# Two-layer deformable convolution block with residual, written as three hand-synchronised phases over all five engines

A Trainium2 kernel in raw Bass, reviewed for correctness before it was run.

## The reference

~~~python
import numpy as np
import jax
import jax.numpy as jnp
def _softmax(x, axis=-1):
    return jax.nn.softmax(x, axis=axis)
def _gelu(x):
    return jax.nn.gelu(x, approximate=True)
def _silu(x):
    return jax.nn.silu(x)
def _sigmoid(x):
    return jax.nn.sigmoid(x)
def _layernorm(x, axis=-1, eps=1e-5):
    m = jnp.mean(x, axis=axis, keepdims=True)
    v = jnp.var(x, axis=axis, keepdims=True)
    return (x - m) / jnp.sqrt(v + eps)
def _scatter_add(tgt, idx, src, axis=0):
    return tgt.at[idx].add(src)
def _segment_sum(src, seg, n):
    return jax.ops.segment_sum(src, seg, n)
kernel_name = 'mk_conv_seq_d1_conv_nchw512_ab5a8a'
def setup_inputs(seed: int = 0):
    np.random.seed(seed)
    _w = jnp.asarray
    def _rec_inputs():
        import jax
        import jax.numpy as jnp
        _gk = jax.random.key(seed)
        x = -0.0001905 + 0.9999 * jax.random.normal(jax.random.fold_in(_gk, 1), (8, 512, 52, 52), jnp.float32)
        return x
    x = _rec_inputs()
    def _L0_conv_setup():
        import jax, jax.numpy as jnp
        import numpy as np
        from jax import lax
        EPS = 1e-05
        SLOPE = 0.1
        def _bilinear(img, y, x):
            N, C, H, W = img.shape
            y0f = jnp.floor(y)
            x0f = jnp.floor(x)
            wy1 = y - y0f
            wx1 = x - x0f
            wy0 = 1.0 - wy1
            wx0 = 1.0 - wx1
            y0 = y0f.astype(jnp.int32)
            x0 = x0f.astype(jnp.int32)
            def gather(yi, xi):
                valid = ((yi >= 0) & (yi < H) & (xi >= 0) & (xi < W)).astype(img.dtype)
                yc = jnp.clip(yi, 0, H - 1)
                xc = jnp.clip(xi, 0, W - 1)
                g = jax.vmap(lambda im, yy, xx: im[:, yy, xx])(img, yc, xc)
                return g * valid[:, None]
            return gather(y0, x0) * (wy0 * wx0)[:, None] + gather(y0, x0 + 1) * (wy0 * wx1)[:, None] + gather(y0 + 1, x0) * (wy1 * wx0)[:, None] + gather(y0 + 1, x0 + 1) * (wy1 * wx1)[:, None]
        def _dcnv2(x, w_off, b_off, w, b, k, pad):
            N, C, H, W = x.shape
            P = k * k
            om = lax.conv_general_dilated(x, w_off, (1, 1), [(pad, pad), (pad, pad)])
            om = om + b_off[None, :, None, None]
            oy, ox = (om[:, :P], om[:, P:2 * P])
            mask = jax.nn.sigmoid(om[:, 2 * P:])
            ki, kj = jnp.meshgrid(jnp.arange(k), jnp.arange(k), indexing='ij')
            base_y = (jnp.arange(H)[None, :, None] + (ki.reshape(P) - pad)[:, None, None]).astype(x.dtype)
            base_x = (jnp.arange(W)[None, None, :] + (kj.reshape(P) - pad)[:, None, None]).astype(x.dtype)
            sy = oy + base_y[None]
            sx = ox + base_x[None]
            val = _bilinear(x, sy, sx) * mask[:, None]
            out = jnp.einsum('ncphw,ocp->nohw', val, w.reshape(w.shape[0], C, P))
            return out + b[None, :, None, None]
        def _bn_lrelu(x, g, b, m, v):
            s = (g / jnp.sqrt(v + EPS))[None, :, None, None]
            y = (x - m[None, :, None, None]) * s + b[None, :, None, None]
            return jnp.where(y > 0, y, SLOPE * y)
        key = jax.random.key(seed)
        ks = jax.random.split(key, 16)
        N, C, H, W = (8, 512, 52, 52)
        Ch = C // 2
        f = jnp.float32
        x = jax.random.normal(ks[0], (N, C, H, W), f)
        w_off1 = jax.random.normal(ks[1], (3, C, 1, 1), f) * 0.01
        b_off1 = jnp.zeros((3,), f)
        w1 = jax.random.normal(ks[2], (Ch, C, 1, 1), f) * (1.0 / np.sqrt(C))
        b1 = jax.random.normal(ks[3], (Ch,), f) * 0.01
        g1 = 1.0 + 0.1 * jax.random.normal(ks[4], (Ch,), f)
        bb1 = 0.1 * jax.random.normal(ks[5], (Ch,), f)
        m1 = 0.1 * jax.random.normal(ks[6], (Ch,), f)
        v1 = 0.5 + jax.random.uniform(ks[7], (Ch,), f)
        w_off2 = jax.random.normal(ks[8], (27, Ch, 3, 3), f) * 0.01
        b_off2 = jnp.zeros((27,), f)
        w2 = jax.random.normal(ks[9], (C, Ch, 3, 3), f) * (1.0 / np.sqrt(Ch * 9))
        b2 = jax.random.normal(ks[10], (C,), f) * 0.01
        g2 = 1.0 + 0.1 * jax.random.normal(ks[11], (C,), f)
        bb2 = 0.1 * jax.random.normal(ks[12], (C,), f)
        m2 = 0.1 * jax.random.normal(ks[13], (C,), f)
        v2 = 0.5 + jax.random.uniform(ks[14], (C,), f)
        return dict(x=x, w_off1=w_off1, b_off1=b_off1, w1=w1, b1=b1, g1=g1, bb1=bb1, m1=m1, v1=v1, w_off2=w_off2, b_off2=b_off2, w2=w2, b2=b2, g2=g2, bb2=bb2, m2=m2, v2=v2)
    _L0_conv_all = _L0_conv_setup()
    _L0_conv_in = {k: v for k, v in _L0_conv_all.items() if k in ('w_off1', 'b_off1', 'w1', 'b1', 'g1', 'bb1', 'm1', 'v1', 'w_off2', 'b_off2', 'w2', 'b2', 'g2', 'bb2', 'm2', 'v2', )}
    del _L0_conv_all
    return {
        "x": x,
        "L0_conv_w_off1": _L0_conv_in["w_off1"],
        "L0_conv_b_off1": _L0_conv_in["b_off1"],
        "L0_conv_w1": _L0_conv_in["w1"],
        "L0_conv_b1": _L0_conv_in["b1"],
        "L0_conv_g1": _L0_conv_in["g1"],
        "L0_conv_bb1": _L0_conv_in["bb1"],
        "L0_conv_m1": _L0_conv_in["m1"],
        "L0_conv_v1": _L0_conv_in["v1"],
        "L0_conv_w_off2": _L0_conv_in["w_off2"],
        "L0_conv_b_off2": _L0_conv_in["b_off2"],
        "L0_conv_w2": _L0_conv_in["w2"],
        "L0_conv_b2": _L0_conv_in["b2"],
        "L0_conv_g2": _L0_conv_in["g2"],
        "L0_conv_bb2": _L0_conv_in["bb2"],
        "L0_conv_m2": _L0_conv_in["m2"],
        "L0_conv_v2": _L0_conv_in["v2"],
    }
def reference(x, L0_conv_w_off1, L0_conv_b_off1, L0_conv_w1, L0_conv_b1, L0_conv_g1, L0_conv_bb1, L0_conv_m1, L0_conv_v1, L0_conv_w_off2, L0_conv_b_off2, L0_conv_w2, L0_conv_b2, L0_conv_g2, L0_conv_bb2, L0_conv_m2, L0_conv_v2):
    import jax
    import jax.numpy as jnp
    def _L0_conv_ref(x, w_off1, b_off1, w1, b1, g1, bb1, m1, v1, w_off2, b_off2, w2, b2, g2, bb2, m2, v2):
        import jax, jax.numpy as jnp
        import numpy as np
        from jax import lax
        EPS = 1e-05
        SLOPE = 0.1
        def _bilinear(img, y, x):
            N, C, H, W = img.shape
            y0f = jnp.floor(y)
            x0f = jnp.floor(x)
            wy1 = y - y0f
            wx1 = x - x0f
            wy0 = 1.0 - wy1
            wx0 = 1.0 - wx1
            y0 = y0f.astype(jnp.int32)
            x0 = x0f.astype(jnp.int32)
            def gather(yi, xi):
                valid = ((yi >= 0) & (yi < H) & (xi >= 0) & (xi < W)).astype(img.dtype)
                yc = jnp.clip(yi, 0, H - 1)
                xc = jnp.clip(xi, 0, W - 1)
                g = jax.vmap(lambda im, yy, xx: im[:, yy, xx])(img, yc, xc)
                return g * valid[:, None]
            return gather(y0, x0) * (wy0 * wx0)[:, None] + gather(y0, x0 + 1) * (wy0 * wx1)[:, None] + gather(y0 + 1, x0) * (wy1 * wx0)[:, None] + gather(y0 + 1, x0 + 1) * (wy1 * wx1)[:, None]
        def _dcnv2(x, w_off, b_off, w, b, k, pad):
            N, C, H, W = x.shape
            P = k * k
            om = lax.conv_general_dilated(x, w_off, (1, 1), [(pad, pad), (pad, pad)])
            om = om + b_off[None, :, None, None]
            oy, ox = (om[:, :P], om[:, P:2 * P])
            mask = jax.nn.sigmoid(om[:, 2 * P:])
            ki, kj = jnp.meshgrid(jnp.arange(k), jnp.arange(k), indexing='ij')
            base_y = (jnp.arange(H)[None, :, None] + (ki.reshape(P) - pad)[:, None, None]).astype(x.dtype)
            base_x = (jnp.arange(W)[None, None, :] + (kj.reshape(P) - pad)[:, None, None]).astype(x.dtype)
            sy = oy + base_y[None]
            sx = ox + base_x[None]
            val = _bilinear(x, sy, sx) * mask[:, None]
            out = jnp.einsum('ncphw,ocp->nohw', val, w.reshape(w.shape[0], C, P))
            return out + b[None, :, None, None]
        def _bn_lrelu(x, g, b, m, v):
            s = (g / jnp.sqrt(v + EPS))[None, :, None, None]
            y = (x - m[None, :, None, None]) * s + b[None, :, None, None]
            return jnp.where(y > 0, y, SLOPE * y)
        h = _bn_lrelu(_dcnv2(x, w_off1, b_off1, w1, b1, 1, 0), g1, bb1, m1, v1)
        h = _bn_lrelu(_dcnv2(h, w_off2, b_off2, w2, b2, 3, 1), g2, bb2, m2, v2)
        return x + h
    def _gn(v, G=32, eps=1e-5):
        B_, C_, H_, W_ = v.shape
        g = v.reshape(B_, G, C_ // G, H_, W_)
        m = jnp.mean(g, axis=(2, 3, 4), keepdims=True)
        s = jnp.var(g, axis=(2, 3, 4), keepdims=True)
        return ((g - m) / jnp.sqrt(s + eps)).reshape(v.shape)
    def _ln_c(v, eps=1e-6):
        m = jnp.mean(v, axis=1, keepdims=True)
        s = jnp.var(v, axis=1, keepdims=True)
        return (v - m) / jnp.sqrt(s + eps)
    def _ln_t(v, eps=1e-5):
        m = jnp.mean(v, axis=-1, keepdims=True)
        s = jnp.var(v, axis=-1, keepdims=True)
        return (v - m) / jnp.sqrt(s + eps)
    def _to_tokens(v):
        B_, C_, H_, W_ = v.shape
        return v.reshape(B_, C_, H_ * W_).transpose(0, 2, 1)
    def _from_tokens(t, like):
        B_, C_, H_, W_ = like.shape
        return t.transpose(0, 2, 1).reshape(B_, C_, H_, W_)
    x = _L0_conv_ref(x, L0_conv_w_off1, L0_conv_b_off1, L0_conv_w1, L0_conv_b1, L0_conv_g1, L0_conv_bb1, L0_conv_m1, L0_conv_v1, L0_conv_w_off2, L0_conv_b_off2, L0_conv_w2, L0_conv_b2, L0_conv_g2, L0_conv_bb2, L0_conv_m2, L0_conv_v2)
    return x
_drawn_inputs = setup_inputs
def setup_inputs(seed=0):
    import zlib
    import numpy as np
    out = dict(_drawn_inputs(seed))
    spreads = {'L0_conv_b_off1': (0.0, 0.557), 'L0_conv_b_off2': (0.0, 0.668)}
    factors = {'L0_conv_b1': 8.0,
     'L0_conv_g1': 5.959,
     'L0_conv_v1': 3.916,
     'L0_conv_w_off2': 3.509,
     'L0_conv_b2': 7.004,
     'L0_conv_g2': 4.165,
     'L0_conv_v2': 3.048}
    for name, (base, spread) in spreads.items():
        noise = np.random.default_rng([zlib.crc32(name.encode()), seed]).standard_normal(out[name].shape)
        drawn = base * np.exp(spread * noise) if base else spread * noise
        out[name] = jnp.asarray(drawn.astype(out[name].dtype))
    for name, factor in factors.items():
        out[name] = (out[name] * factor).astype(out[name].dtype)
    return out
~~~

## The kernel

A first version; none has passed the check yet.

The kernel computes both modulated deformable convolutions, with folded batch norm, leaky ReLU and the residual, on one core. Phase 1 applies the 1x1 weights before sampling and writes a DRAM table whose rows pair each pixel with the one below, so one gathered run holds four bilinear corners. Phase 2 samples layer 1, forms the 3x3 offsets from transposed activations and plans layer 2. Phase 3 gathers nine taps per tile, multiplies with split hi/lo f32r operands, turns the result back to channel-major and adds x.

~~~python
from contextlib import ExitStack
import numpy as np
import concourse.bass as bass
from concourse import mybir
N_IMAGES, C_OUT, HEIGHT, WIDTH = 8, 512, 52, 52
C_MID = C_OUT // 2
IMAGE = HEIGHT * WIDTH
P = 128
PIXELS = N_IMAGES * IMAGE
TILES = PIXELS // P
CHUNK = 13
CHUNKS = TILES // CHUNK
CHUNK_PX = CHUNK * P
TAPS = 9
GROUP = 3
GROUPS = TAPS // GROUP
TABLE_ROWS = PIXELS + WIDTH
EPS, SLOPE = 1e-5, 0.1
ROUND = 1.5 * 2.0**23
HALVES = ((0, 7), (7, 6))
SLOTS = 7
TAIL = 2 * P
def pixel_constants():
    g = np.arange(PIXELS)
    y, x, first = g % IMAGE // WIDTH, g % WIDTH, g // IMAGE * IMAGE + WIDTH
    where = np.zeros((TILES + 1, P, 3), np.float32)
    where[0, :, 2] = WIDTH
    where[1:] = np.stack([y, x, first], -1).reshape(TILES, P, 3)
    inside = np.zeros((TILES + 1, P, TAPS), np.float32)
    for k in range(TAPS):
        ty, tx = y + k // 3 - 1, x + k % 3 - 1
        inside[1:, :, k] = ((ty >= 0) & (ty < HEIGHT) & (tx >= 0) & (tx < WIDTH)).reshape(TILES, P)
    shift = np.array([[k // 3 - 1 for k in range(TAPS)] + [k % 3 - 1 for k in range(TAPS)]], np.float32)
    return where.transpose(1, 0, 2).copy(), inside.transpose(1, 0, 2).copy(), shift
def pieces(first, count):
    end = (first // IMAGE + 1) * IMAGE
    cut = end - first if first < end < first + count else count // 2
    return [((first + o) // IMAGE, (first + o) % IMAGE, o, n) for o, n in ((0, cut), (cut, count - cut))]
def deformable_kernel(nc, x, w1, norm1, w_off2, w2, norm2, b_off1, b_off2, where, inside, shift,
                      identity, out):
    f32, f32r = mybir.dt.float32, mybir.dt.float32r
    u32, u16 = mybir.dt.uint32, mybir.dt.uint16
    ALU, ACT, AX = mybir.AluOpType, mybir.ActivationFunctionType, mybir.AxisListType
    ds = bass.ds
    table1 = nc.dram_tensor("table1", [TABLE_ROWS, 2 * C_MID], f32, kind="Internal").ap()
    table2 = nc.dram_tensor("table2", [TABLE_ROWS, 2 * C_MID], f32, kind="Internal").ap()
    KT1 = C_OUT // P
    KT2 = C_MID // P
    N1 = C_MID + 3
    N_OFF = 3 * TAPS
    SLABS = TAPS * KT2
    NORMS = 5
    with ExitStack() as ctx:
        def sb(name, shape, dt=f32):
            return ctx.enter_context(nc.sbuf_tensor(name, shape, dt))
        def ps(name, cols):
            return ctx.enter_context(nc.psum_tensor(name, [P, cols], f32))
        def sem(name):
            return ctx.enter_context(nc.semaphore(name))
        w2_hi = sb("w2_hi", [P, SLABS, C_OUT], f32r)
        w2_lo = sb("w2_lo", [P, SLABS, C_OUT], f32r)
        val_hi = sb("val_hi", [P, GROUPS, GROUP * C_MID], f32r)
        val_lo = sb("val_lo", [P, GROUPS, GROUP * C_MID], f32r)
        weights2 = sb("weights2", [P, 4, (TILES + 1) * TAPS])
        index2 = sb("index2", [P, (TILES + 1) * TAPS], u16)
        bias2 = sb("bias2", [P, C_OUT])
        ident = sb("ident", [P, P])
        boff1 = sb("boff1", [P, 3])
        boff2 = sb("boff2", [P, N_OFF])
        shifts = sb("shifts", [P, 2 * TAPS])
        row_cur = sb("row_cur", [P, 16], u32)
        area_a = sb("area_a", [P, KT1 * CHUNK_PX + KT1 * N1])
        x_sb = area_a[:, 0:KT1 * CHUNK_PX].rearrange("p (k n) -> p k n", k=KT1)
        w1_sb = area_a[:, KT1 * CHUNK_PX:].rearrange("p (k n) -> p k n", k=KT1)
        HT = TAIL + CHUNK_PX + 64
        h_stage = area_a[:, 0:CHUNK * C_MID].rearrange("p (t c) -> p t c", t=CHUNK)
        h_t = area_a[:, CHUNK * C_MID:CHUNK * C_MID + KT2 * HT].rearrange("p (k n) -> p k n", k=KT2)
        stage = x_sb
        area_b = sb("area_b", [P, TAPS * 4 * C_MID])
        HALF_SLABS = SLABS // 2
        w2_raw = area_b[:, 0:HALF_SLABS * C_OUT].rearrange("p (s n) -> p s n", s=HALF_SLABS)
        at = HALF_SLABS * C_OUT
        norm1_sb = area_b[:, at:at + NORMS * C_MID].rearrange("p (v n) -> p v n", v=NORMS)
        at += NORMS * C_MID
        norm2_sb = area_b[:, at:at + NORMS * C_OUT].rearrange("p (v n) -> p v n", v=NORMS)
        gather1 = area_b[:, 0:SLOTS * 4 * C_MID].rearrange("p (s q c) -> p s q c", s=SLOTS, q=4)
        at = SLOTS * 4 * C_MID
        inside_sb = area_b[:, at:at + (TILES + 1) * TAPS].rearrange("p (t k) -> p t k", k=TAPS)
        gather2 = area_b[:, :].rearrange("p (s q c) -> p s q c", s=TAPS, q=4)
        y_stage = weights2[:, :, :].rearrange("p q n -> p (q n)")[:, 0:CHUNK * N1]\
            .rearrange("p (t c) -> p t c", t=CHUNK)
        C_SIZE = 4050
        area_c = sb("area_c", [P, C_SIZE])
        at = 0
        def part(n):
            nonlocal at
            at += n
            assert at <= C_SIZE, at
            return area_c[:, at - n:at]
        woff_sb = part(KT2 * TAPS * N_OFF).rearrange("p (k n) -> p k n", k=KT2)
        weights1 = part(4 * TILES).rearrange("p (q t) -> p q t", q=4)
        index1 = part(TILES)
        bias1 = part(C_MID)
        where_sb = part((TILES + 1) * 3).rearrange("p (t v) -> p t v", v=3)
        om = part(CHUNK * N_OFF).rearrange("p (t n) -> p t n", t=CHUNK)
        spot = part(CHUNK * 2 * TAPS)
        corner = part(CHUNK * 2 * TAPS)
        near = part(CHUNK * 2 * TAPS)
        far = part(CHUNK * 2 * TAPS)
        gate = part(CHUNK * TAPS)
        prod = far_y = part(TAPS * N_OFF)
        at = 0
        val = part(TAPS * C_MID).rearrange("p (g k c) -> p g k c", g=GROUPS, k=GROUP)
        acc_sb = part(C_OUT)
        z_sb = part(C_OUT)
        z_act = part(C_OUT)
        h_pre = val_tmp = sb("h_pre", [P, 2, C_MID])
        psum_t = ps("psum_t", GROUPS * 1024)
        psum_acc = ps("psum_acc", 512)
        psum_out = ps("psum_out", 512)
        gather_cleared = sem("gather_cleared")
        def group_t(g):
            return psum_t[:, 1024 * g:1024 * g + GROUP * C_MID]
        def sample_plan(dve, link, gate_ready, om_ready, tiles, k, raw, slot, base, wts, rows,
                        gate_count):
            n = tiles * 2 * k
            o = om[:, 0:tiles, 0:3 * k]
            def two(t):
                return t[:, 0:n].rearrange("p (t v) -> p t v", t=tiles)
            def axis(t, a):
                return two(t)[:, :, a * k:(a + 1) * k]
            b_off = (boff1 if k == 1 else boff2)[:, 0:3 * k]
            yx = where_sb[:, ds(slot, tiles), 0:2]
            first = where_sb[:, ds(slot, tiles), 2:3]
            m = gate[:, 0:tiles * k].rearrange("p (t k) -> p t k", k=k)
            nc.vector.tensor_tensor(o, raw, b_off.unsqueeze(1).to_broadcast([P, tiles, 3 * k]), ALU.add)\
                .then_inc(om_ready, 1)
            dve.wait_ge(om_ready, gate_count + 1)
            if k == 1:
                link(nc.vector.tensor_tensor(two(spot), o[:, :, 0:2], yx, ALU.add))
            else:
                for a in range(2):
                    last = nc.vector.tensor_tensor(
                        axis(spot, a), yx[:, :, a:a + 1].to_broadcast([P, tiles, k]),
                        shifts[:, a * k:(a + 1) * k].unsqueeze(1).to_broadcast([P, tiles, k]), ALU.add)
                link(last)
                link(nc.vector.tensor_tensor(two(spot), o[:, :, 0:2 * k], two(spot), ALU.add))
            link(nc.vector.tensor_scalar(two(corner), two(spot), 0.0, float(HEIGHT - 1), ALU.max, ALU.min))
            link(nc.vector.tensor_scalar(two(corner), two(corner), -0.5, ROUND, ALU.add, ALU.add))
            link(nc.vector.tensor_scalar(two(corner), two(corner), ROUND, None, ALU.subtract))
            link(nc.vector.tensor_tensor(two(spot), two(spot), two(corner), ALU.subtract))
            link(nc.vector.tensor_scalar(two(near), two(spot), -1.0, 1.0, ALU.mult, ALU.add))
            link(nc.vector.scalar_tensor_tensor(out=two(near), in0=two(spot), scalar=1.0, in1=two(near),
                                                op0=ALU.add, op1=ALU.min))
            link(nc.vector.tensor_scalar(two(far), two(spot), -1.0, 2.0, ALU.mult, ALU.add))
            link(nc.vector.scalar_tensor_tensor(out=two(far), in0=two(far), scalar=0.0, in1=two(spot),
                                                op0=ALU.max, op1=ALU.min))
            dve.wait_ge(gate_ready, gate_count)
            for t in (near, far):
                last = nc.vector.scalar_tensor_tensor(out=axis(t, 0), in0=axis(t, 0), scalar=0.0, in1=m,
                                                      op0=ALU.max, op1=ALU.mult)
            link(last)
            for q, (ty, tx) in enumerate(((near, near), (far, near), (near, far), (far, far))):
                nc.vector.scalar_tensor_tensor(
                    out=wts[:, q, base].rearrange("p (t k) -> p t k", k=k), in0=axis(tx, 1), scalar=0.0,
                    in1=axis(ty, 0), op0=ALU.max, op1=ALU.mult)
            link(nc.vector.scalar_tensor_tensor(out=axis(spot, 0), in0=axis(corner, 0), scalar=float(WIDTH),
                                                in1=axis(corner, 1), op0=ALU.mult, op1=ALU.add))
            link(nc.vector.tensor_tensor(rows[:, base].rearrange("p (t k) -> p t k", k=k), axis(spot, 0),
                                         first.to_broadcast([P, tiles, k]), ALU.add))
        def linker(dve, done):
            count = [0]
            def link(ins):
                count[0] += 1
                ins.then_inc(done, 1)
                dve.wait_ge(done, count[0])
            return link, count
        def table_writes(eng, table, source, c, half, written):
            j, n = HALVES[half]
            for row, col in ((WIDTH, 0), (0, C_MID)):
                dst = table[ds(c * CHUNK_PX + row + j * P, n * P), col:col + C_MID]
                eng.dma_start(dst.rearrange("(t p) c -> p t c", p=P), source[:, j:j + n, 0:C_MID])\
                    .then_inc(written, 16)
        with ExitStack() as phase:
            def sem(name):
                return phase.enter_context(nc.semaphore(name))
            const_loaded = sem("const_loaded")
            x_loaded = [sem("x_loaded_a"), sem("x_loaded_b")]
            raw_loaded = [sem("raw_loaded_a"), sem("raw_loaded_b")]
            x_used = sem("x_used")
            y_copied = sem("y_copied")
            table_written = [sem("table_written_a"), sem("table_written_b")]
            root_ready = sem("root_ready")
            var_ready = sem("var_ready")
            edge_cleared = sem("edge_cleared")
            edge_written = sem("edge_written")
            w1_scaled = sem("w1_scaled")
            w2_split = sem("w2_split")
            om_ready = sem("om_ready")
            gate_ready = sem("gate_ready")
            chain = sem("chain")
            setup = sem("setup")
            block = phase.enter_context(nc.Block())
            CONSTS = 10
            def y_bank(j):
                b = j % 7
                return psum_acc[:, 0:N1] if b == 6 else psum_t[:, 512 * b:512 * b + N1]
            @block.sync
            def _(sp):
                sp.dma_start(w1_sb, w1.rearrange("(k p) n -> p k n", p=P)).then_inc(const_loaded, 16)
                sp.dma_start(norm1_sb, norm1.unsqueeze(0).to_broadcast([P, NORMS, C_MID]))\
                    .then_inc(const_loaded, 16)
                for c in range(CHUNKS):
                    for half, (j, n) in enumerate(HALVES):
                        if c:
                            sp.wait_ge(x_used, CHUNK * (c - 1) + j + n)
                        for image, px, o, count in pieces(c * CHUNK_PX + j * P, n * P):
                            sp.dma_start(x_sb[:, :, j * P + o:j * P + o + count],
                                         x[image].rearrange("(k p) n -> p k n", p=P)[:, :, px:px + count])\
                                .then_inc(x_loaded[half], 16)
                    if c == 0:
                        for dst, src in (
                            (norm2_sb, norm2.unsqueeze(0).to_broadcast([P, NORMS, C_OUT])),
                            (boff1[:, :], b_off1.to_broadcast([P, 3])),
                            (boff2[:, :], b_off2.to_broadcast([P, N_OFF])),
                            (shifts[:, :], shift.to_broadcast([P, 2 * TAPS])),
                            (ident[:, :], identity),
                            (where_sb, where),
                        ):
                            sp.dma_start(dst, src).then_inc(const_loaded, 16)
                        for k in range(KT2):
                            sp.dma_start(woff_sb[:, k, :].rearrange("p (t n) -> p t n", t=TAPS),
                                         w_off2[:, k * P:(k + 1) * P, :].rearrange("t p n -> p t n"))\
                                .then_inc(const_loaded, 16)
            @block.gpsimd
            def _(pool):
                nc.gpsimd.memset(h_pre[:, 0, :], 0.0).then_inc(edge_cleared, 1)
                pool.wait_ge(edge_cleared, 1)
                for table in (table1, table2):
                    for row, col in ((0, 0), (PIXELS, C_MID)):
                        pool.dma_start(table[row:row + WIDTH, col:col + C_MID], h_pre[0:WIDTH, 0, :])\
                            .then_inc(edge_written, 16)
                for part_no in range(2):
                    if part_no:
                        pool.wait_ge(w2_split, HALF_SLABS)
                    pool.dma_start(w2_raw, w2[part_no * HALF_SLABS * P:(part_no + 1) * HALF_SLABS * P, :]
                                   .rearrange("(s p) n -> p s n", p=P)).then_inc(raw_loaded[part_no], 16)
                pool.wait_ge(edge_written, 64)
            @block.tensor
            def _(pe):
                pe.wait_ge(w1_scaled, 1)
                with pe.Fori(0, CHUNKS) as c:
                    for half, (j0, n) in enumerate(HALVES):
                        pe.wait_ge(x_loaded[half], (c + 1) * 32)
                        for j in range(j0, j0 + n):
                            pe.wait_ge(y_copied, c * CHUNK + j + 1)
                            for k in range(KT1):
                                last = nc.tensor.matmul(y_bank(j),
                                                        x_sb[:, k, j * P:(j + 1) * P], w1_sb[:, k, :],
                                                        start=(k == 0), stop=(k == KT1 - 1))
                            last.then_inc(x_used, 1)
            @block.scalar
            def _(act):
                for layer, norm in ((0, norm1_sb), (1, norm2_sb)):
                    act.wait_ge(var_ready, layer + 1)
                    nc.scalar.activation(norm[:, 1, :], norm[:, 1, :], ACT.Sqrt).then_inc(root_ready, 1)
                act.sem_inc(y_copied, 6)
                for half in range(2):
                    act.sem_inc(table_written[half], 32)
                with act.Fori(0, CHUNKS) as c:
                    for half, (j0, n) in enumerate(HALVES):
                        act.wait_ge(table_written[half], (c + 1) * 32)
                        act.wait_ge(om_ready, c + 1)
                        for j in range(j0, j0 + n):
                            act.wait_ge(x_used, c * CHUNK + j + 1)
                            nc.scalar.activation(y_stage[:, j, :], y_bank(j), ACT.Copy).then_inc(y_copied, 1)
                        act.wait_ge(y_copied, c * CHUNK + 6 + j0 + n)
                        table_writes(act, table1, y_stage, c, half, table_written[half])
                    act.wait_ge(om_ready, c + 2)
                    nc.scalar.activation(gate[:, 0:CHUNK].unsqueeze(2), om[:, :, 2:3], ACT.Sigmoid)\
                        .then_inc(gate_ready, 1)
                for half in range(2):
                    act.wait_ge(table_written[half], (CHUNKS + 1) * 32)
            @block.vector
            def _(dve):
                link, count = linker(dve, setup)
                def fold(norm, bias):
                    link(nc.vector.reciprocal(norm[:, 1, :], norm[:, 1, :]))
                    link(nc.vector.tensor_tensor(norm[:, 0, :], norm[:, 0, :], norm[:, 1, :], ALU.mult))
                    link(nc.vector.tensor_tensor(bias, norm[:, 4, :], norm[:, 2, :], ALU.subtract))
                    link(nc.vector.tensor_tensor(bias, bias, norm[:, 0, :], ALU.mult))
                    link(nc.vector.tensor_tensor(bias, bias, norm[:, 3, :], ALU.add))
                dve.sem_inc(om_ready, 1)
                dve.wait_ge(const_loaded, 16 * CONSTS)
                for norm in (norm1_sb, norm2_sb):
                    nc.vector.tensor_scalar(norm[:, 1, :], norm[:, 1, :], EPS, None, ALU.add)\
                        .then_inc(var_ready, 1)
                dve.wait_ge(root_ready, 1)
                fold(norm1_sb, bias1)
                for k in range(KT1):
                    last = nc.vector.tensor_tensor(w1_sb[:, k, 0:C_MID], w1_sb[:, k, 0:C_MID],
                                                   norm1_sb[:, 0, :], ALU.mult)
                last.then_inc(w1_scaled, 1)
                dve.wait_ge(root_ready, 2)
                fold(norm2_sb, bias2[:, :])
                def split(part_no):
                    dve.wait_ge(raw_loaded[part_no], 16)
                    for s in range(HALF_SLABS):
                        hi = w2_hi[:, part_no * HALF_SLABS + s, :]
                        lo = w2_lo[:, part_no * HALF_SLABS + s, :]
                        link(nc.vector.tensor_tensor(w2_raw[:, s, :], w2_raw[:, s, :], norm2_sb[:, 0, :],
                                                     ALU.mult))
                        link(nc.vector.tensor_copy(hi, w2_raw[:, s, :]))
                        nc.vector.tensor_tensor(lo, w2_raw[:, s, :], hi.bitcast(f32), ALU.subtract)\
                            .then_inc(w2_split, 1)
                def plan_chunk(c):
                    dve.wait_ge(y_copied, (c + 1) * CHUNK + 6)
                    steps = [0]
                    def link_in_chunk(ins):
                        steps[0] += 1
                        ins.then_inc(chain, 1)
                        dve.wait_ge(chain, c * PLAN_STEPS_1 + steps[0])
                    sample_plan(dve, link_in_chunk, gate_ready, om_ready, CHUNK, 1,
                                y_stage[:, :, C_MID:], c * CHUNK + 1, ds(c * CHUNK, CHUNK), weights1,
                                index1, c + 1)
                    assert steps[0] == PLAN_STEPS_1, steps
                split(0)
                plan_chunk(0)
                split(1)
                with dve.Fori(1, CHUNKS) as c:
                    plan_chunk(c)
        with ExitStack() as phase:
            def sem(name):
                return phase.enter_context(nc.semaphore(name))
            inside_loaded = sem("inside_loaded")
            h_t_cleared = sem("h_t_cleared")
            rows_copied = sem("rows_copied")
            gathered = [sem(f"gathered1_{s}") for s in range(SLOTS)]
            sampled = sem("sampled")
            summed = sem("summed")
            h_ready = sem("h_ready")
            h_transposed = sem("h_transposed")
            h_t_ready = sem("h_t_ready")
            tail_kept = sem("tail_kept")
            convolved = sem("convolved")
            masked = sem("masked")
            reduced = sem("reduced")
            table_written = [sem("table2_written_a"), sem("table2_written_b")]
            om_ready = sem("om2_ready")
            gate_ready = sem("gate2_ready")
            chain = sem("chain2")
            block = phase.enter_context(nc.Block())
            def bank(j):
                j %= CHUNK
                return 512 * (j % 3 if j < CHUNK - 2 else j - (CHUNK - 2))
            def t_bank(j):
                return psum_t[:, bank(j):bank(j) + C_MID]
            def off_bank(j):
                return psum_t[:, 3 * 512 + bank(j):3 * 512 + bank(j) + TAPS * N_OFF]
            @block.sync
            def _(sp):
                sp.dma_start(inside_sb, inside).then_inc(inside_loaded, 16)
                sp.wait_ge(inside_loaded, 16)
            @block.gpsimd
            def _(pool):
                with pool.Fori(0, CHUNKS) as c:
                    for half, (j0, n) in enumerate(HALVES):
                        pool.wait_ge(sampled, c * CHUNK + j0 + n)
                        nc.gpsimd.tensor_copy(row_cur[:, j0:j0 + n], index1[:, ds(c * CHUNK + j0, n)])\
                            .then_inc(rows_copied, 1)
                        pool.wait_ge(rows_copied, 2 * c + half + 1)
                        for j in range(j0, j0 + n):
                            back = SLOTS if j >= SLOTS else CHUNK if j + SLOTS >= CHUNK else CHUNK - SLOTS
                            pool.wait_ge(sampled, c * CHUNK + j + 1 - back + CHUNK)
                            pool.sem_inc(gather_cleared, 1)
                            nc.gpsimd.indirect_dma_start(
                                gather1[:, j % SLOTS, :, :].rearrange("p q c -> p (q c)"), None,
                                table1, bass.IndirectOffsetOnAxis(ap=row_cur[:, j:j + 1], axis=0))\
                                .then_inc(gathered[j % SLOTS], 16)
            def conv_offsets(j):
                at = TAIL + (j - 1) * P
                for k in range(TAPS):
                    s = at + (k // 3 - 1) * WIDTH + k % 3 - 1
                    for kt in range(KT2):
                        last = nc.tensor.matmul(off_bank(j)[:, k * N_OFF:(k + 1) * N_OFF],
                                                h_t[:, kt, s:s + P],
                                                woff_sb[:, kt, k * N_OFF:(k + 1) * N_OFF],
                                                start=(kt == 0), stop=(kt == KT2 - 1))
                last.then_inc(convolved, 1)
            @block.tensor
            def _(pe):
                def transpose_h(c, j):
                    pe.wait_ge(h_ready, c * CHUNK + j + 1)
                    pe.wait_ge(h_t_ready, c * CHUNK + j + 1)
                    for kt in range(KT2):
                        last = nc.tensor.transpose(t_bank(j)[:, kt * P:(kt + 1) * P],
                                                   h_stage[:, j, kt * P:(kt + 1) * P], ident[:, :])
                    last.then_inc(h_transposed, 1)
                with pe.Fori(0, CHUNKS) as c:
                    for j in range(CHUNK):
                        transpose_h(c, j)
                        pe.wait_ge(h_t_ready, c * CHUNK + j + 1 + 2)
                        if j == 0:
                            pe.wait_ge(tail_kept, c + 1)
                        pe.wait_ge(masked, c * CHUNK + j + 1)
                        conv_offsets(j)
                pe.wait_ge(masked, CHUNKS * CHUNK + 1)
                conv_offsets(CHUNK)
            @block.scalar
            def _(act):
                act.sem_inc(h_t_ready, 2)
                for half in range(2):
                    act.sem_inc(table_written[half], 32)
                act.wait_ge(h_t_cleared, 1)
                act.sem_inc(tail_kept, 1)
                with act.Fori(0, CHUNKS) as c:
                    for half, (j0, n) in enumerate(HALVES):
                        for j in range(j0, j0 + n):
                            act.wait_ge(h_transposed, c * CHUNK + j + 1)
                            act.wait_ge(convolved, c * CHUNK + j)
                            nc.scalar.activation(h_t[:, :, TAIL + j * P:TAIL + (j + 1) * P],
                                                 t_bank(j).rearrange("p (k n) -> p k n", k=KT2),
                                                 ACT.Copy).then_inc(h_t_ready, 1)
                        act.wait_ge(h_ready, c * CHUNK + j0 + n)
                        table_writes(act, table2, h_stage, c, half, table_written[half])
                    act.wait_ge(h_t_ready, (c + 1) * CHUNK + 2)
                    nc.scalar.activation(h_t[:, :, 0:TAIL], h_t[:, :, CHUNK_PX:CHUNK_PX + TAIL],
                                         ACT.Copy).then_inc(tail_kept, 1)
                    act.wait_ge(tail_kept, c + 2)
                    act.wait_ge(om_ready, c + 2)
                    nc.scalar.activation(gate.rearrange("p (t k) -> p t k", k=TAPS),
                                         om[:, :, 2 * TAPS:], ACT.Sigmoid).then_inc(gate_ready, 1)
                act.wait_ge(om_ready, CHUNKS + 2)
                act.wait_ge(gate_ready, CHUNKS)
                nc.scalar.activation(gate[:, 0:TAPS].unsqueeze(1), om[:, 0:1, 2 * TAPS:],
                                     ACT.Sigmoid).then_inc(gate_ready, 1)
                for half in range(2):
                    act.wait_ge(table_written[half], (CHUNKS + 1) * 32)
            @block.vector
            def _(dve):
                nc.vector.memset(h_t, 0.0).then_inc(h_t_cleared, 1)
                dve.sem_inc(sampled, CHUNK)
                dve.sem_inc(masked, 2)
                dve.sem_inc(om_ready, 1)
                dve.wait_ge(inside_loaded, 16)
                def sample_h(c, j):
                    nth = c * CHUNK + j
                    uses = 2 if j + SLOTS < CHUNK or j >= SLOTS else 1
                    nth_use = c * uses + (1 if j >= SLOTS else 0)
                    dve.wait_ge(gathered[j % SLOTS], (nth_use + 1) * 16)
                    v = h_pre[:, j % 2, :]
                    for q in range(4):
                        ins = nc.vector.scalar_tensor_tensor(
                            out=v, in0=gather1[:, j % SLOTS, q, :], scalar=weights1[:, q, ds(nth, 1)],
                            in1=bias1 if q == 0 else v, op0=ALU.mult, op1=ALU.add)
                        if q < 3:
                            ins.then_inc(summed, 1)
                            dve.wait_ge(summed, 3 * nth + q + 1)
                    ins.then_inc(sampled, 1)
                    dve.wait_ge(sampled, nth + 1 + CHUNK)
                    nc.vector.scalar_tensor_tensor(out=h_stage[:, j, :], in0=v, scalar=SLOPE, in1=v,
                                                   op0=ALU.mult, op1=ALU.max).then_inc(h_ready, 1)
                def offsets(c, j):
                    nth = c * CHUNK + j
                    dve.wait_ge(convolved, nth + 1)
                    dve.wait_ge(reduced, nth + 1)
                    taps = prod.rearrange("p (k n) -> p k n", k=TAPS)
                    nc.vector.tensor_tensor(
                        taps, off_bank(j).rearrange("p (k n) -> p k n", k=TAPS),
                        inside_sb[:, ds(nth, 1), :].rearrange("p t k -> p (t k)").unsqueeze(2)
                        .to_broadcast([P, TAPS, N_OFF]), ALU.mult).then_inc(masked, 1)
                    dve.wait_ge(masked, nth + 1 + 2)
                    nc.vector.tensor_reduce(om[:, j % CHUNK, :], prod.rearrange("p (k n) -> p n k", k=TAPS),
                                            AX.X, ALU.add).then_inc(reduced, 1)
                dve.sem_inc(reduced, 1)
                dve.wait_ge(h_t_cleared, 1)
                with dve.Fori(0, CHUNKS) as c:
                    for j in range(CHUNK):
                        if j in (0, HALVES[1][0]):
                            dve.wait_ge(table_written[0 if j == 0 else 1], (c + 1) * 32)
                        sample_h(c, j)
                        if j:
                            offsets(c, j - 1)
                    offsets(c, CHUNK - 1)
                    dve.wait_ge(reduced, (c + 1) * CHUNK + 1)
                    steps = [0]
                    def link_in_chunk(ins):
                        steps[0] += 1
                        ins.then_inc(chain, 1)
                        dve.wait_ge(chain, c * PLAN_STEPS_2 + steps[0])
                    sample_plan(dve, link_in_chunk, gate_ready, om_ready, CHUNK, TAPS, om[:, :, :],
                                c * CHUNK, ds(c * CHUNK * TAPS, CHUNK * TAPS), weights2, index2, c + 1)
                    assert steps[0] == PLAN_STEPS_2, steps
                nth = CHUNKS * CHUNK
                dve.wait_ge(convolved, nth + 1)
                nc.vector.tensor_tensor(
                    prod.rearrange("p (k n) -> p k n", k=TAPS),
                    off_bank(CHUNK).rearrange("p (k n) -> p k n", k=TAPS),
                    inside_sb[:, nth, :].unsqueeze(2).to_broadcast([P, TAPS, N_OFF]), ALU.mult)\
                    .then_inc(masked, 1)
                dve.wait_ge(masked, nth + 1 + 2)
                nc.vector.tensor_reduce(om[:, 0, :], prod.rearrange("p (k n) -> p n k", k=TAPS),
                                        AX.X, ALU.add).then_inc(reduced, 1)
                dve.wait_ge(reduced, nth + 2)
                more = [CHUNKS * PLAN_STEPS_2]
                def link_last(ins):
                    more[0] += 1
                    ins.then_inc(chain, 1)
                    dve.wait_ge(chain, more[0])
                sample_plan(dve, link_last, gate_ready, om_ready, 1, TAPS, om[:, 0:1, :], nth,
                            slice(nth * TAPS, (nth + 1) * TAPS), weights2, index2, CHUNKS + 1)
        with ExitStack() as phase:
            def sem(name):
                return phase.enter_context(nc.semaphore(name))
            x_loaded = [sem("residual_loaded_a"), sem("residual_loaded_b")]
            stored = [sem("stored_a"), sem("stored_b")]
            rows_copied = sem("rows_copied3")
            gathered = [sem(f"gathered3_{g}") for g in range(GROUPS)]
            scaled = sem("scaled")
            summed = sem("summed3")
            sampled = sem("sampled3")
            transposed = sem("transposed")
            hi_ready = sem("hi_ready")
            lo_ready = sem("lo_ready")
            multiplied = sem("multiplied")
            acc_copied = sem("acc_copied")
            biased = sem("biased")
            activated = sem("activated")
            turned = sem("turned")
            finished = sem("finished")
            block = phase.enter_context(nc.Block())
            @block.sync
            def _(sp):
                def load(c, half):
                    j, n = HALVES[half]
                    for image, px, o, count in pieces(c * CHUNK_PX + j * P, n * P):
                        sp.dma_start(stage[:, :, j * P + o:j * P + o + count],
                                     x[image].rearrange("(k p) n -> p k n", p=P)[:, :, px:px + count])\
                            .then_inc(x_loaded[half], 16)
                for half in range(2):
                    load(0, half)
                for c in range(CHUNKS):
                    for half, (j, n) in enumerate(HALVES):
                        sp.wait_ge(finished, c * CHUNK + j + n)
                        for image, px, o, count in pieces(c * CHUNK_PX + j * P, n * P):
                            sp.dma_start(out[image].rearrange("(k p) n -> p k n", p=P)[:, :, px:px + count],
                                         stage[:, :, j * P + o:j * P + o + count])\
                                .then_inc(stored[half], 16)
                        sp.wait_ge(stored[half], (c + 1) * 32)
                        if c + 1 < CHUNKS:
                            load(c + 1, half)
            @block.gpsimd
            def _(pool):
                with pool.Fori(0, TILES) as t:
                    for g in range(GROUPS):
                        pool.wait_ge(sampled, t * GROUPS + g + 1)
                        nc.gpsimd.tensor_copy(row_cur[:, g * GROUP:(g + 1) * GROUP],
                                              index2[:, ds((t + 1) * TAPS + g * GROUP, GROUP)])\
                            .then_inc(rows_copied, 1)
                        pool.wait_ge(rows_copied, t * GROUPS + g + 1)
                        pool.sem_inc(gather_cleared, 1)
                        for k in range(g * GROUP, (g + 1) * GROUP):
                            nc.gpsimd.indirect_dma_start(
                                gather2[:, k, :, :].rearrange("p q c -> p (q c)"), None, table2,
                                bass.IndirectOffsetOnAxis(ap=row_cur[:, k:k + 1], axis=0))\
                                .then_inc(gathered[g], 16)
            def following(t, g):
                return (t, g + 1) if g + 1 < GROUPS else (t + 1, 0)
            def weight(t, k, q):
                return weights2[:, q, ds((t + 1) * TAPS + k, 1)]
            @block.scalar
            def _(act):
                def scale(t, g):
                    act.wait_ge(gathered[g], (t + 1) * 16 * GROUP)
                    act.wait_ge(transposed, t * GROUPS + g + 1)
                    for k in range(GROUP):
                        ins = nc.scalar.activation(val[:, g, k, :], gather2[:, g * GROUP + k, 0, :],
                                                   ACT.Copy, scale=weight(t, g * GROUP + k, 0))
                    ins.then_inc(scaled, 1)
                def upper(t, g):
                    act.wait_ge(transposed, t * GROUPS + g + 1 + GROUPS)
                    act.wait_ge(multiplied, t * GROUPS + g + 1)
                    nc.scalar.activation(val_hi[:, g, :], group_t(g), ACT.Copy).then_inc(hi_ready, 1)
                def copy_acc(t):
                    act.wait_ge(multiplied, (t + 2) * GROUPS)
                    act.wait_ge(biased, t + 1)
                    nc.scalar.activation(acc_sb, psum_acc[:, :], ACT.Copy).then_inc(acc_copied, 1)
                def tile(t, first=False, last=False):
                    for g in range(GROUPS):
                        if not (last and g == GROUPS - 1):
                            scale(*following(t, g))
                        upper(t, g)
                        if g == 0 and not first:
                            copy_acc(t - 1)
                scale(0, 0)
                tile(0, first=True)
                with act.Fori(1, TILES - 1) as t:
                    tile(t)
                tile(TILES - 1, last=True)
                copy_acc(TILES - 1)
            @block.vector
            def _(dve):
                def sample(t, g):
                    dve.wait_ge(scaled, t * GROUPS + g + 1)
                    for q in range(1, 4):
                        for k in range(GROUP):
                            ins = nc.vector.scalar_tensor_tensor(
                                out=val[:, g, k, :], in0=gather2[:, g * GROUP + k, q, :],
                                scalar=weight(t, g * GROUP + k, q), in1=val[:, g, k, :],
                                op0=ALU.mult, op1=ALU.add)
                        if q < 3:
                            ins.then_inc(summed, 1)
                            dve.wait_ge(summed, (t * GROUPS + g) * 2 + q)
                        else:
                            ins.then_inc(sampled, 1)
                def lower(t, g):
                    dve.wait_ge(hi_ready, t * GROUPS + g + 1)
                    dve.wait_ge(multiplied, t * GROUPS + g + 1)
                    nc.vector.tensor_tensor(val_lo[:, g, :], group_t(g), val_hi[:, g, :].bitcast(f32),
                                            ALU.subtract).then_inc(lo_ready, 1)
                def bias_and_relu(t):
                    dve.wait_ge(acc_copied, t + 1)
                    dve.wait_ge(activated, t + 1)
                    nc.vector.tensor_tensor(z_sb, acc_sb, bias2[:, :], ALU.add).then_inc(biased, 1)
                    dve.wait_ge(biased, t + 1 + 1)
                    dve.wait_ge(turned, t + 1)
                    nc.vector.scalar_tensor_tensor(out=z_act, in0=z_sb, scalar=SLOPE, in1=z_sb,
                                                   op0=ALU.mult, op1=ALU.max).then_inc(activated, 1)
                def residual(t, j, half, c):
                    dve.wait_ge(x_loaded[half], (c + 1) * 32)
                    dve.wait_ge(turned, t + 1 + 1)
                    here = stage[:, :, ds(j * P, P)]
                    nc.vector.tensor_tensor(here, psum_out[:, :].rearrange("p (k n) -> p k n", k=KT1),
                                            here, ALU.add).then_inc(finished, 1)
                def tile(t, j_before, first=False, last=False, half=0, c=0):
                    for g in range(GROUPS):
                        if not (last and g == GROUPS - 1):
                            sample(*following(t, g))
                        lower(t, g)
                        if g == 0 and not first:
                            bias_and_relu(t - 1)
                        if g == 1 and not first:
                            residual(t - 1, j_before, half, c)
                dve.sem_inc(sampled, GROUPS)
                dve.sem_inc(lo_ready, GROUPS)
                dve.sem_inc(biased, 1)
                dve.sem_inc(activated, 1)
                sample(0, 0)
                tile(0, 0, first=True)
                def finish_chunk(c, tiles):
                    for half, (j0, n) in enumerate(HALVES):
                        n = min(n, tiles - j0)
                        with dve.Fori(j0, j0 + n) as j:
                            tile(c * CHUNK + j + 1, j, half=half, c=c)
                with dve.Fori(0, CHUNKS - 1) as c:
                    finish_chunk(c, CHUNK)
                finish_chunk(CHUNKS - 1, CHUNK - 2)
                tile(TILES - 1, CHUNK - 2, last=True, half=1, c=CHUNKS - 1)
                bias_and_relu(TILES - 1)
                residual(TILES - 1, CHUNK - 1, 1, CHUNKS - 1)
            @block.tensor
            def _(pe):
                def transpose(t, g):
                    pe.wait_ge(sampled, t * GROUPS + g + 1 + GROUPS)
                    pe.wait_ge(lo_ready, t * GROUPS + g + 1)
                    for k in range(GROUP):
                        for kt in range(KT2):
                            n = (k * KT2 + kt) * P
                            last = nc.tensor.transpose(group_t(g)[:, n:n + P],
                                                       val[:, g, k, kt * P:(kt + 1) * P], ident[:, :])
                    last.then_inc(transposed, 1)
                def multiply(t, g):
                    pe.wait_ge(lo_ready, t * GROUPS + g + 1 + GROUPS)
                    for s in range(GROUP * KT2):
                        slab = g * GROUP * KT2 + s
                        for a, b in ((val_hi, w2_hi), (val_hi, w2_lo), (val_lo, w2_hi)):
                            last = nc.tensor.matmul(
                                psum_acc[:, :], a[:, g, s * P:(s + 1) * P], b[:, slab, :],
                                start=(slab == 0 and b is w2_hi and a is val_hi),
                                stop=(slab == SLABS - 1 and a is val_lo))
                    last.then_inc(multiplied, 1)
                def turn(t):
                    pe.wait_ge(activated, t + 1 + 1)
                    for k in range(KT1):
                        last = nc.tensor.transpose(psum_out[:, k * P:(k + 1) * P],
                                                   z_act[:, k * P:(k + 1) * P], ident[:, :])
                    last.then_inc(turned, 1)
                def tile(t, first=False, last=False):
                    for g in range(GROUPS):
                        if not (last and g == GROUPS - 1):
                            transpose(*following(t, g))
                        if g == 0 and not first:
                            pe.wait_ge(acc_copied, t)
                        if g == 1 and not first:
                            turn(t - 1)
                        multiply(t, g)
                pe.sem_inc(transposed, GROUPS)
                pe.sem_inc(multiplied, GROUPS)
                pe.sem_inc(turned, 1)
                transpose(0, 0)
                tile(0, first=True)
                with pe.Fori(1, TILES - 1) as t:
                    tile(t)
                tile(TILES - 1, last=True)
                turn(TILES - 1)
PLAN_STEPS_1 = 12
PLAN_STEPS_2 = 13
def kernel(**inputs):
    import concourse.bacc as bacc
    from concourse.bass_utils import run_bass_kernel_spmd as run
    a = {k.removeprefix("L0_conv_"): np.asarray(v) for k, v in inputs.items()}
    where, inside, shift = pixel_constants()
    arrays = {
        "x": a["x"].reshape(N_IMAGES, C_OUT, IMAGE),
        "w1": np.concatenate([a["w1"][:, :, 0, 0], a["w_off1"][:, :, 0, 0]]).T,
        "norm1": np.stack([a[n] for n in ("g1", "v1", "m1", "bb1", "b1")]),
        "w_off2": a["w_off2"].transpose(2, 3, 1, 0).reshape(TAPS, C_MID, 3 * TAPS),
        "w2": a["w2"].transpose(2, 3, 1, 0).reshape(TAPS * C_MID, C_OUT),
        "norm2": np.stack([a[n] for n in ("g2", "v2", "m2", "bb2", "b2")]),
        "b_off1": a["b_off1"].reshape(1, 3),
        "b_off2": a["b_off2"].reshape(1, 3 * TAPS),
        "where": where,
        "inside": inside,
        "shift": shift,
        "identity": np.eye(P, dtype=np.float32),
    }
    arrays = {k: np.ascontiguousarray(v) for k, v in arrays.items()}
    nc = bacc.Bacc("TRN2", target_bir_lowering=False, num_devices=1)
    args = [nc.dram_tensor(k, v.shape, mybir.dt.from_np(v.dtype), kind="ExternalInput").ap()
            for k, v in arrays.items()]
    out = nc.dram_tensor("out", (N_IMAGES, C_OUT, IMAGE), mybir.dt.float32, kind="ExternalOutput").ap()
    deformable_kernel(nc, *args, out)
    r = run(nc, [arrays], core_ids=[0])
    return r.results[0]["out"].reshape(N_IMAGES, C_OUT, HEIGHT, WIDTH)
~~~

## The check

The check is the build for the chip, then a run in the instruction-level simulator with its race detector on. The run must end, and the outputs must be finite and agree with the reference within bounds. The ways it can end:

A. it passes
B. a data race: two accesses to the same memory (SBUF, PSUM or DRAM) that nothing orders, a PSUM bank conflict among them
C. a semaphore race: a wait that different increments can meet, or an increment or clear that is not ordered with a wait and can change what the wait sees
D. deadlock or hang: instructions wait on each other for ever, whether the build finds the cycle, the simulator stops, or the run times out
E. NaN or inf turns up in an output or on the way
F. wrong values: finite, but they differ from the reference by more than the check allows
G. a read of memory that was never written or still holds another tile's data, or an access out of bounds
H. the build refuses the kernel: no space, an operand or instruction that the hardware rules do not allow, or a check of the builder such as low-precision accumulation
I. the chip stops the program with an error

## The review, before the run

**Space.** The named SBUF tensors come to about 208,400 bytes per partition, under the roughly 208 KiB (212,992 bytes) that the Trainium skill's SBUF page leaves usable. `area_c` peaks at 3,840 of 4,050 floats. PSUM takes 6+1+1 banks. Aliases such as `y_stage` in `weights2` and `h_t` over `w1_sb` only cross phases, and each phase drains its DMAs before its block ends.

**Phase 1.**
- `y_bank` reuses a bank after 7 tiles, or 6 across a chunk edge. `act.sem_inc(y_copied, 6)` with the wait for `c * CHUNK + j + 1` proves tile nth-6 was copied.
- x reloads wait on `x_used`. Each half always has two pieces, so 32 per chunk is exact.
- `CONSTS = 10` matches 2+6+2 loads.
- `y_stage` is protected by `table_written` and `om_ready`.
- `PLAN_STEPS_1 = 12` and `PLAN_STEPS_2 = 13` match the linked calls.

**Phase 2.**
- Gather slots have reuse distance 7, 13 or 6, and `back` gives exactly these. `nth_use` counts two uses per chunk except for slot 6.
- `bank(j)` runs 0,1,2,…,0,1,0,1, so the least distance is 2. The seeds of 2 on `h_t_ready` and `masked` cover that.
- ACT overwrites `h_t` only after `convolved` reaches nth. The tail copy follows the last conv that reads the old tail.
- The final `conv_offsets(CHUNK)` reads up to column 1973 of 1984, which the memset zeroed. Its waits of 170, 172 and 171 equal the totals available.
- Taps share a bank, but each two-matmul group closes before the next `start`. That clears bits and not data, as the skill's PSUM page says.

**Phase 3.**
- `val`, `val_hi`, `val_lo` and `group_t` are each guarded one tile back by seeds of 3.
- `copy_acc(168)` waits for 510 = 3+507.
- `turn(t)` never waits on `finished`. It waits for `activated` of tile t, and DVE issues that after `residual(t-1)`. In-order completion on DVE therefore frees `psum_out`.
- DVE tiles run 0, 1–156, 157–167 and 168, so `finished` reaches 169.
- Following PE, ACT and DVE through tiles 0 and 1 shows no cyclic wait.

**Semaphores shared by DMAs.** Waits on `table_written`, `gathered` and `stored` ask for the full total issued, so partial completions cannot meet them. Seeding `table_written` with 32 before its first DMA departs from the skill's DMA advice that such a semaphore start at zero. The counts still close. `gather_cleared` is incremented and never waited on, which is harmless.

**Indices and uninitialised reads.** `corner` is the clamped position rounded after subtracting 0.5. At 51 this gives 50.5, which ties to 50, so corners stay in 0..50. The largest row is 18928+2650+52 = 21630. The gathered run ends with row 21631 of 21684, and all of it is written. Values fit u16. The dummy slot 0 yields a legal row and is never used, since weights are read at `(t + 1) * TAPS`.

**Numerics.** The tents `min(1+d,1-d)` and `min(d,2-d)`, clamped at zero, reproduce zero padding on both sides. The gate multiplies only the y factor. Corner order matches the table layout. Sampling commutes with the 1x1 convolution. The norm order g, v, m, bb, b matches `fold`. Three hi/lo products keep near-fp32 accuracy.

**Least trust.** The gather passes a 1024-wide destination with `table1`, whose rows are 512 wide. It relies on the index stepping by the table's row while the length comes from the destination. Register-held offsets on pointer scalars, as in `scale=weight(...)`, and the fresh semaphores of each phase starting at zero also rest on the builder. Nothing in the code contradicts these uses.

Chances: A 0.52, B 0.09, C 0.07, D 0.05, E 0.02, F 0.07, G 0.05, H 0.11, I 0.02.

Forecast: A

## The result

The version passed the check.

## Why

One run is shown and it passed. No earlier try and no run with a part left out is shown, so every slip named below is not run; its effect is read from the code.

**Seeds equal the shortest reuse distance.** Phase 2 picks a bank by `512 * (j % 3 if j < CHUNK - 2 else j - (CHUNK - 2))`. Over a chunk of 13 tiles the banks are 0,1,2,0,1,2,0,1,2,0,1,0,1, and the next chunk starts at 0. The shortest distance is 2.

PE waits for `c * CHUNK + j + 1` on `h_t_ready` and on `masked`, both seeded with 2. Tile nth may therefore start only when tile nth-2 has been evacuated. Read alone, such a wait with a seed of 3 would no longer prove that. As written, for the tiles of the chunk loop the banks are also covered in two other ways: before tile nth, PE has passed `pe.wait_ge(h_t_ready, c * CHUNK + j + 1 + 2)` for tile nth-1, and DVE does `offsets` of tile nth-2 before the `sample_h` of tile nth that raises `h_ready`; the final `conv_offsets(CHUNK)` has no `sample_h` of its own and rests on its wait on `masked`.

Phase 1 follows the same rule. `b = j % 7` gives a distance of 7 inside a chunk, 6 across a chunk edge for banks 0 to 5, and 13 for bank 6. `act.sem_inc(y_copied, 6)` matches the shortest.

**Gather slots.** `back` is 7, 13 or 6, which are the true distances for `j % SLOTS` with 13 tiles per chunk. A constant 7 would release a slot one tile too early at the start of each chunk after the first. `sampled` is incremented by the fourth corner's instruction, the last reader of the slot.

**Sliding window of `h_t`.** Copying tile nth waits on `convolved` reaching nth. Convolution nth-1 reads at most 53 columns into tile nth-1, so the overwritten columns are free. The tail copy follows ACT's last copy of the chunk, which has waited for the convolutions up to j = 11. Only j = 0 and j = 1 read the old tail. The final convolution ends at column 1973 of 1984, in columns the memset cleared.

**DMA counts.** `x_loaded`, `table_written`, `gathered` and `stored` are waited on at the full total issued so far, and the next batch of DMAs on the same semaphore is issued only after that wait has been met. `pieces` always returns two parts, so 32 per half is exact. A single part when a half lies inside one image would leave the wait for `(c + 1) * 32` unmet.

**Phase 3.** In code order within each group of a tile, PE does `transpose` of the next group, the `acc_copied` wait (group 0 only), `turn` of the previous tile (group 1 only), then `multiply`. DVE does `sample` of the next group, `lower`, then `bias_and_relu` or `residual` of the previous tile.
- `turn(t-1)` needs `activated`, which DVE raises in group 0, before the group 1 `lower` that `multiply` awaits. No cycle forms.
- `psum_out` is free for `turn(t)` because DVE, whose queue is in order, issues `residual(t-1)` before the instruction that raises `activated` for t.
- `psum_acc` is protected by `pe.wait_ge(acc_copied, t)` before the `start` of tile t.
- `group_t(g)` is read by ACT and then by DVE, ordered by `hi_ready`, and rewritten only after `lo_ready`. Without the `hi_ready` wait, both engines could read one bank together.

**Indices and numerics.** Clamping to 51 and rounding after `-0.5` gives corners 0 to 50. The last gathered run covers rows 21630 and 21631 of 21684. Dropping the `-0.5` would round to the nearest pixel, so a fraction above one half would lose its left or upper neighbour, and it would allow corner 51, whose lower neighbour in the table belongs to the next image or the zero rows. Fractions are taken from the unclamped position, so the tents go to zero outside the image. Slot 0 of the lagged plan is a dummy, and phase 3 skips it with `(t + 1) * TAPS`.

**Not settled.** The error margin is not shown, so whether two f32r products would have been enough is open. The purpose of `gather_cleared`, which nothing waits on, is also open. A passing run cannot show which guards are needed and which are spare.

## On a chip

The Trainium skill's DMA page asks that a semaphore be 0 at its first DMA use, while ACT adds 32 to each `table_written` first; the simulator accepted this and no chip run is shown. Speed and real engine timing are likewise not shown.

## The review in hindsight

The forecast was right. One useful step was to compute each shortest reuse distance and set it against its seed: 6 against `y_copied`, 2 against `h_t_ready` and `masked`, and 7, 13 or 6 against `back`. The walk through phase 3 then excluded a cyclic wait and found what frees `psum_out` although `turn` never waits on `finished`.

One place went unexamined. `h_pre[:, j % 2, :]` alternates inside a chunk, but 13 is odd, so tile 12 and tile 0 of the next chunk use the same half. It is safe because every phase 2 access to it is on DVE, and the chained plan steps stand between the two tiles.

"Its waits of 170, 172 and 171 equal the totals available" does not name the semaphores. It holds for DVE's `convolved`, `masked` and `reduced`. PE's own wait of 170 on `masked` is one below the 171 already available.

The gather whose row is half its destination, marked as least trusted, was accepted and gave right values.

## What to carry to other kernels

When a ring of buffers does not divide the loop length, list the slot order across the loop edge and compare the shortest distance with the semaphore's seed. In a hand-synchronised pipeline, write each engine's waits in code order for two neighbouring tiles before judging deadlock.
